# A change to a kernel

A Trainium2 kernel in raw Bass. Each change is traced through the code before it is run; then its result is given, and at the end why.

## The inputs

From the reference program:

~~~python
kernel_name = 'mk_seq_preln_d1_jaxref_r8_72e79f'
~~~

The reference program's inputs, by name, type and shape:

~~~text
L0_attn_x: float32 [2, 1024, 128]
L0_attn_W_attn: float32 [128, 384]
L0_attn_b_attn: float32 [384]
L0_attn_W_proj: float32 [128, 128]
L0_attn_b_proj: float32 [128]
L0_ffn_Wg: float32 [8, 128]
L0_ffn_W1: float32 [8, 512, 128]
L0_ffn_b1: float32 [8, 512]
L0_ffn_Wo: float32 [128, 256]
L0_ffn_bo: float32 [128]
~~~

## The kernel

This version passes the check below. Parts that the changes do not touch are left out, as marked.

~~~python
import concourse.bass as bass
from concourse import mybir
from contextlib import ExitStack
F32 = mybir.dt.float32
F32R = mybir.dt.float32r
U32 = mybir.dt.uint32
ALU = mybir.AluOpType
ACT = mybir.ActivationFunctionType
AX = mybir.AxisListType
P = 128
B, T, C = 2, 1024, 128
H, DH = 16, 8
WIN, POOLED, LEVELS = 64, 8, 4
NB = T // WIN
GH = 4
NG = H // GH
UNITS = B * NG
LK = LEVELS * POOLED
TT = T // P
SLOTS = 3
HR = GH * DH
VC = HR + GH
SR = SLOTS * HR
E, HID = 8, 256
TOPK = 2
LN_EPS, GATE_EPS = 1e-5, 1e-9
QSCALE = 1.0 / float(DH) ** 0.5
PAD = WIN
C_IDENT = 0
C_BAND = C_IDENT + P
C_POOLW = C_BAND + WIN
C_DEN = C_POOLW + 1
C_IOTA = C_DEN + GH
C_SPREAD = C_IOTA + E
C_HEAD = C_SPREAD + P
C_COLS = C_HEAD + GH
def shape_constants(np):
    c = np.zeros((P, C_COLS), np.float32)
    c[:, C_IDENT:C_IDENT + P] = np.eye(P)
    key, qry = np.arange(P)[:, None], np.arange(WIN)[None, :]
    c[:, C_BAND:C_BAND + WIN] = np.where((key > qry) & (key <= qry + WIN), np.finfo(np.float32).max, 0.0)
    weight = POOLED * 2.0 ** ((np.arange(P) % LK) // POOLED)
    c[:, C_POOLW] = weight
    for j in range(GH):
        c[j * LK:(j + 1) * LK, C_DEN + j] = weight[:LK]
    c[:, C_IOTA:C_IOTA + E] = np.arange(E)
    c[0:H, C_SPREAD:C_SPREAD + C] = np.arange(C)[None, :] // DH == np.arange(H)[:, None]
    for r in range(SR + 2 * GH):
        c[r, C_HEAD + r % GH] = 1.0
    return c
def weights_by_input(np, inputs):
    def paired(w, bias):
        rows = np.array(w, np.float32)
        rows[C - 1] = bias
        last = np.array(np.broadcast_to(w[C - 1], w.shape), np.float32)
        last[C - 1] = 0.0
        return rows, last
    def by_row(w):
        w = np.array(w, np.float32)
        for t in range(2):
            part = w[..., t * C:(t + 1) * C]
            part[...] = part.reshape(part.shape[:-1] + (NG, GH, DH)).swapaxes(-1, -2).reshape(part.shape).copy()
        return w
    wqkv, wqkv_last = paired(by_row(inputs["L0_attn_W_attn"]), by_row(inputs["L0_attn_b_attn"]))
    w1, w1_last = paired(np.asarray(inputs["L0_ffn_W1"]).transpose(2, 0, 1).reshape(C, E * 2 * HID), np.asarray(inputs["L0_ffn_b1"]).reshape(-1))
    wg, wg_last = paired(np.asarray(inputs["L0_ffn_Wg"]).T, 0.0)
    wo = np.asarray(inputs["L0_ffn_Wo"]).T.reshape(2, P, C).transpose(1, 0, 2)
    return {
        "x": inputs["L0_attn_x"], "wqkv": np.stack([wqkv, wqkv_last], 1), "w_proj": inputs["L0_attn_W_proj"], "b_proj": inputs["L0_attn_b_proj"],
        "wg": np.stack([wg, wg_last], 1), "w1": np.stack([w1.reshape(C, E, 2 * HID), w1_last.reshape(C, E, 2 * HID)], 2), "wo": wo,
        "b_o": inputs["L0_ffn_bo"], "shape_constants": shape_constants(np),
    }
GENERAL = {"xT", "qk", "kp", "v", "pv", "guard", "shiftT", "spread", "proj", "x2T", "gatelog", "hidT", "y"}
ACT_LAST = {"v", "hidT"}
ACT_FIRST = {"xT", "qk", "kp", "x2T"}
LAG = 3
GUARD_AT = [2, 0, 0, 5, 3, 1, 0]
HEADS_AT = {(u, (5 if u == NG - 1 else 6) + j): [(u + 2, j)] for u in range(UNITS - 2) if u + 2 != NG for j in range(GH)}
HEADS_AT.update({(NG - 1, 0): [(NG, 0), (NG, 1)], (NG - 1, 1): [(NG, 2), (NG, 3)]})
HEADS_BY_DVE = [("heads", 0, 2), ("heads", 0, 3)]
SPU = 2 + NB // 2
def schedule():
# ... lines 83 to 87 left out
    def mask():
        s.append(("mask",) + unmasked.pop(0))
    def attend():
        u, k = local.pop(0)
        s.append(("out", u, k))
        if k % 4 == 1:
            s.extend(norms)
            norms.clear()
        if k % 4 == 3:
            norms.append(("values", u, k // 4))
        if k == NB // 2 - 1:
            norms.append(("norm", u))
# ... lines 100 to 113 left out
    for u in range(UNITS):
# ... lines 115 to 133 left out
        if u % NG == NG - 1:
            mask()
            while local:
                if len(local) == 1 and u == NG - 1:
                    s.append(("pv", 1))
                attend()
            if u == UNITS - 1:
                s += norms + [("gate", 0, 3)]
            norms.clear()
    beside = {
        (0, 4): [("rden", 1)], (1, 4): [("spread", 1, 0), ("spread", 1, 1)], (3, 1): [("proj", 1, 0)],
        (3, 3): [("stat2", 1, 0)], (3, 5): [("proj", 1, 1)], (4, 2): [("stat2", 1, 1)], (4, 6): [("apply2", 1, 0)],
        (4, 7): [("apply2", 1, 1)], (5, 2): [("x2T", 1, 0)], (5, 4): [("x2T", 1, 1)], (6, 0): [("gatelog", 1, 0)],
# ... lines 147 to 149 left out
    for t in range(B * TT):
        for e in range(E):
            s.append(("hidden", t, e))
            s += beside.get((t, e), [])
            if t and e == 5:
                s.append(("hidT", t - 1))
            if t and e == 7:
                s.append(("y", t - 1))
    return s + [("hidT", B * TT - 1), ("y", B * TT - 1)]
SCHEDULE = schedule()
GEN = [s for s in SCHEDULE if s[0] in GENERAL]
GEN_AT = {s: n for n, s in enumerate(GEN)}
GEN_BANKS = 3
SCORE_BANKS = 3
HID_BANKS = 5
P_RING = 5
SIG_RING, TMP_RING = 3, 5
LAST_BY_PE = 2
LAST_EXPERTS = [(B * TT - 1, e) for e in range(E - LAST_BY_PE, E)]
STAGES = 3
LN_TILES = TT // 2
def build(nc, x_d, wqkv_d, wproj_d, bproj_d, wg_d, w1_d, wo_d, bo_d, const_d, out_d):
    ctx = ExitStack()
    with ctx:
        def sb(name, shape, dt=F32):
            return ctx.enter_context(nc.sbuf_tensor(name, shape, dt))
        def sem(name):
            return ctx.enter_context(nc.semaphore(name))
        const = sb("const", [P, C_COLS])
        ident = const[:, C_IDENT:C_IDENT + P]
        band = const[:, C_BAND:C_BAND + WIN]
        xres = sb("xres", [P, B * TT, C])
        xnorm = sb("xnorm", [P, B * TT, C])
        attT = sb("attT", [P, T])
        denom = sb("denom", [P, T])
        wqkv = attT[:, 0:6 * C].rearrange("p (n c) -> p n c", n=2)
        wqkv_hi = sb("wqkv_hi", [P, 3 * C], F32R)
        wqkv_lo = sb("wqkv_lo", [P, 3 * C], F32R)
        dcomp = sb("dcomp", [P, P])
# ... lines 189 to 194 left out
        pool_sum = [sb(f"pool_sum{l}", [P, T // (POOLED << l)]) for l in range(LEVELS)]
        xpool = sb("xpool", [P, NB, LEVELS, POOLED])
        xpool_hi = sb("xpool_hi", [P, NB, LK], F32R)
        xpool_lo = sb("xpool_lo", [P, NB, LK], F32R)
        arena = sb("arena", [P, 4, T], F32R)
        q_hi, q_lo, k_hi, k_lo = (arena[:, n, :] for n in range(4))
        kpool_hi = sb("kpool_hi", [P, NB * LK], F32R)
        kpool_lo = sb("kpool_lo", [P, NB * LK], F32R)
        vwin = sb("vwin", [P, NB, C])
        vpool = sb("vpool", [P, NB, NG, VC])
        qst = [sb(f"qst{i}", [P, T], F32R) for i in range(2)]
        qmk = [sb(f"qmk{i}", [P, GH, T], F32R) for i in range(2)]
# ... lines 207 to 209 left out
        vaug = [sb(f"vaug{i}", [P, NB // 2, GH, VC]) for i in range(2)]
        work = sb("work", [P, P_RING * 512 + 2 * NB * WIN])
        prob = [work[:, i * 512:(i + 1) * 512].rearrange("p (c j q) -> p c j q", c=2, j=GH) for i in range(P_RING)]
        probp = [work[:, P_RING * 512 + i * T:P_RING * 512 + (i + 1) * T].rearrange("p (c q) -> p c q", q=WIN) for i in range(2)]
# ... lines 214 to 223 left out
        w1_stage = [sb("w1_stage", [P, 2, 2 * HID]), sb("w1_stage2", [P, 2, 2 * HID]), xnorm[:, 0:TT, :].rearrange("p (n t) c -> p n (t c)", n=2)]
        w1T_hi = qmk[0][:, :, :].rearrange("p a (b n) -> p (a b) n", b=2)
        w1T_lo = arena[:, :, :].rearrange("p a (b n) -> p (a b) n", b=2)
        woT = sb("woT", [P, 2, C])
# ... lines 228 to 230 left out
        x2T = [(xT_hi, xT_lo), (kst[0], kst[1])]
        glog = sb("glog", [P, TT, E])
        gtop = sb("gtop", [P, TT, 8])
        gidx = sb("gidx", [P, TT, 8], U32)
        gidx_f = sb("gidx_f", [P, TT, TOPK])
        gexp = sb("gexp", [P, TT, E])
        gsel = sb("gsel", [P, 2, TT, E])
        gsum = sb("gsum", [P, 4, TT])
        comb = sb("comb", [P, B * TT, E])
        csum = sb("csum", [P, B * TT])
        ring = [work[:, i * HID:(i + 1) * HID] for i in range(SIG_RING + TMP_RING + 4)]
        sig, gtmp = ring[0:SIG_RING], ring[SIG_RING:SIG_RING + TMP_RING]
        gacc = ring[SIG_RING + TMP_RING:SIG_RING + TMP_RING + 2]
        hidT = [r.rearrange("p (a q) -> p a q", a=2) for r in ring[SIG_RING + TMP_RING + 2:]]
        ybias = sb("ybias", [P, C])
        yout = [sb(f"yout{i}", [P, C]) for i in range(2)]
        bank = [ctx.enter_context(nc.psum_tensor(f"bank{i}", [P, 512], F32)) for i in range(8)]
        def gen_bank(step):
            return bank[5 + GEN_AT[step] % GEN_BANKS]
        x_in = [sem(f"x_in{b}") for b in range(3)]
        const_in, wqkv_in, late_in = sem("const_in"), sem("wqkv_in"), sem("late_in")
        w1_in = [sem(f"w1_in{i}") for i in range(STAGES)]
        mask_done = sem("mask_done")
        xt_ready = sem("xt_ready")
        den_in, rden_ready, rden_in = sem("den_in"), sem("rden_ready"), sem("rden_in")
        zero_ready = sem("zero_ready")
        ones_ready = sem("ones_ready")
        heads_ready = sem("heads_ready")
        wqkv_ready = sem("wqkv_ready")
        gen_full = sem("gen_full")
        gen_hi = sem("gen_hi")
        gen_dve = sem("gen_dve")
        gen_act = sem("gen_act")
        veps_ready, rstd_ready, nmr_ready = sem("veps_ready"), sem("rstd_ready"), sem("nmr_ready")
        xn_ready, ln2_ready = sem("xn_ready"), sem("ln2_ready")
        xb_ready = sem("xb_ready")
        pool_ready = sem("pool_ready")
        shift_ready = sem("shift_ready")
        qst_in = [sem(f"qst_in{i}") for i in range(2)]
        kst_in = [sem(f"kst_in{i}") for i in range(2)]
        qmk_in = [sem(f"qmk_in{i}") for i in range(2)]
        pv_act = sem("pv_act")
        pkm_ready = sem("pkm_ready")
        shift_in = [sem(f"shift_in{i}") for i in range(2)]
        pks_in = sem("pks_in")
        score_full, exp_done, out_done, norm_done, vaug_ready = (sem(n) for n in ("score_full", "exp_done", "out_done", "norm_done", "vaug_ready"))
        w1_whole, w1_high, w1_ready = sem("w1_whole"), sem("w1_high"), sem("w1_ready")
        wg_ready = sem("wg_ready")
        gsub_ready, gexp_ready = sem("gsub_ready"), sem("gexp_ready")
        hid_full, sig_done, hid_done, acc_done = (sem(n) for n in ("hid_full", "sig_done", "hid_done", "acc_done"))
        out_sent = [sem(f"out_sent{i}") for i in range(2)]
        dve_step, pool_step = sem("dve_step"), sem("pool_step")
        def wait_gen_done(eng, step):
            kind = step[0] in ACT_LAST
            n = sum((s[0] in ACT_LAST) == kind for s in GEN[:GEN_AT[step] + 1])
            eng.wait_ge(gen_act if kind else gen_dve, n)
        def wait_gen_full(eng, step):
            eng.wait_ge(gen_full, GEN_AT[step] + 1)
        def wait_gen_hi(eng, step):
            eng.wait_ge(gen_hi, sum(s[0] in ACT_FIRST for s in GEN[:GEN_AT[step] + 1]))
        def wait_unit_loads(eng, u, *sems):
            for pair, n in sems:
                eng.wait_ge(pair[u % 2], 16 * n * (u // 2 + 1))
        def pv_part(eng, bk, ci, j):
            src = slice(ci * LK, (ci + 1) * LK)
            out = vpool[j * LK:(j + 1) * LK, ci:NB:4, :, j * DH:(j + 1) * DH]
            val = bk[src, :].rearrange("p (c g x) -> p c g x", c=4, g=NG)[:, :, :, j * DH:(j + 1) * DH]
            weight = const[src, C_POOLW:C_POOLW + 1]
            if ci >= 2:
                return eng.activation(out, val, ACT.Copy, scale=weight)
            return eng.tensor_scalar(out, val, weight, None, ALU.mult)
        def head_columns(eng, u, j):
            eng.wait_ge(pks_in, 48 * (u + 1))
            if u >= 2:
                eng.wait_ge(score_full, (u - 2) * SPU + 2)
            out = pkm[u % 2][0:SR, :, j, :]
            src = pks[:, :].bitcast(F32).rearrange("p (c k) -> p c k", k=LK)
            mine = const[0:SR, C_HEAD + j:C_HEAD + j + 1]
            if ("heads", u, j) in HEADS_BY_DVE:
                eng.tensor_scalar(out, src, mine, None, ALU.mult).then_inc(pkm_ready, 1)
            else:
                eng.activation(out, src, ACT.Copy, scale=mine).then_inc(pkm_ready, 1)
        PV_PARTS = [(ci, j) for ci in range(2) for j in range(GH)]
        QST, KST, QMK, SHIFT = (qst_in, 3), (kst_in, 3), (qmk_in, 4), (shift_in, 2)
        block = ctx.enter_context(nc.Block())
        @block.sync
        def _(sp):
            xv = x_d.rearrange("b (t p) c -> b p t c", p=P)
            sp.dma_start(xres[:, 0:TT // 2, :], xv[0, :, 0:TT // 2, :]).then_inc(x_in[0], 16)
            sp.dma_start(xres[:, TT // 2:TT, :], xv[0, :, TT // 2:TT, :]).then_inc(x_in[1], 16)
            sp.dma_start(const[:, :], const_d).then_inc(const_in, 16)
            sp.dma_start(xres[:, TT:2 * TT, :], xv[1]).then_inc(x_in[2], 16)
            sp.dma_start(wproj[:, :], wproj_d).then_inc(late_in, 16)
# ... lines 324 to 327 left out
            def move(dst, src):
                return sp.dma_start(dst.bitcast(F32), src.bitcast(F32))
            def load_w1(n):
                sp.dma_start(w1_stage[n % STAGES][:, :, :], w1_d[:, n]).then_inc(w1_in[n % STAGES], 16)
            def load_queries(u):
                b, g, s = u // NG, u % NG, u % 2
                rows = slice(g * HR, (g + 1) * HR)
                wait_gen_done(sp, ("qk", b, 0, 1))
                if u >= 2:
                    sp.wait_ge(score_full, (u - 2) * SPU + 2)
                    wait_unit_loads(sp, u - 2, QMK)
                for n, src in enumerate((q_hi, q_hi, q_lo)):
                    move(qst[s][n * HR:(n + 1) * HR, :], src[rows, :]).then_inc(qst_in[s], 16)
            def load_pooled(u):
                b, g, s = u // NG, u % NG, u % 2
                rows = slice(g * HR, (g + 1) * HR)
                if u:
                    sp.wait_ge(pkm_ready, GH * u)
                wait_gen_done(sp, ("kp", b))
                for n, src in enumerate((kpool_hi, kpool_lo, kpool_hi)):
                    move(pks[n * HR:(n + 1) * HR, :], src[rows, :]).then_inc(pks_in, 16)
            def load_stacks(u):
                load_queries(u)
                load_pooled(u)
            def load_keys(u):
                g, s = u % NG, u % 2
                rows = slice(g * HR, (g + 1) * HR)
                wait_gen_done(sp, ("qk", u // NG, 1, 1))
                if u >= 2:
                    sp.wait_ge(score_full, (u - 1) * SPU)
                for n, src in enumerate((k_hi, k_lo, k_hi)):
                    move(kst[s][n * HR:(n + 1) * HR, PAD:], src[rows, :]).then_inc(kst_in[s], 16)
            def load_head_queries(u):
                s = u % 2
                wait_unit_loads(sp, u, QST)
                if u < 2:
                    sp.wait_ge(zero_ready, 2 * u + 2)
                for j in range(GH):
                    move(qmk[s][j:SR:GH, j, :], qst[s][j:SR:GH, :]).then_inc(qmk_in[s], 16)
            def load_local(u):
                load_keys(u)
                load_head_queries(u)
            def load_shift(u):
                s = u % 2
                wait_gen_done(sp, ("shiftT", u))
                move(qmk[s][SR:SR + 2, :, :], nshiftT[:, :]).then_inc(shift_in[s], 16)
                move(qst[s][SR:SR + 2 * GH, :], nshiftT[:, :]).then_inc(shift_in[s], 16)
            def load_denominators(b):
                sp.wait_ge(norm_done, NG * (b + 1))
                for g in range(NG):
                    sp.dma_start(dcomp[g * HR:(g + 1) * HR, :], denom[g * HR:g * HR + GH, :]).then_inc(den_in, 16)
            def load_reciprocals(b):
                sp.wait_ge(rden_ready, b + 1)
                sp.dma_start(rden, dcomp[:, :]).then_inc(rden_in, 16)
# ... lines 382 to 420 left out
        def _(gp):
            steps = [0]
            def then(ins):
                steps[0] += 1
                ins.then_inc(pool_step, 1)
                gp.wait_ge(pool_step, steps[0])
            then(gp.memset(nhalf[:, :], -0.5))
            def rstd_of(n):
                cols = slice(LN_TILES * (n % 2), LN_TILES * (n % 2 + 1))
                gp.wait_ge(veps_ready, n + 1)
                gp.tensor_tensor(rstd[:, cols], veps[:, cols], nhalf[:, cols], ALU.pow).then_inc(rstd_ready, 1)
                if n >= 2 * B:
                    gp.wait_ge(rstd_ready, n + 1)
                    then(gp.tensor_tensor(nmr[:, cols], mv[:, cols, 0], rstd[:, cols], ALU.mult))
                    gp.tensor_scalar(nmr[:, cols], nmr[:, cols], -1.0, None, ALU.mult).then_inc(nmr_ready, 1)
            def add_bproj(b):
                gp.wait_ge(xn_ready, 2 * (b + 1))
                gp.wait_ge(late_in, 80)
                gp.tensor_tensor(xres[:, b * TT:(b + 1) * TT, :], xres[:, b * TT:(b + 1) * TT, :],
                                 bproj_b[:, :].unsqueeze(1).broadcast_to([P, TT, C]), ALU.add).then_inc(xb_ready, 1)
            def values_of(hu):
                u, h = hu // 2, hu % 2
                b, g = u // NG, u % NG
# ... lines 444 to 446 left out
                if hu >= 2:
                    gp.wait_ge(out_done, 4 * (hu - 1))
                half = NB // 2
                for j in range(GH):
# ... lines 451 to 453 left out
            def blank_keys(i):
                then(gp.memset(kst[i][:, 0:PAD].bitcast(F32), 0.0))
                gp.memset(kst[i][SR:SR + 2, :].bitcast(F32), 1.0).then_inc(zero_ready, 1)
                gp.wait_ge(zero_ready, 2 * i + 1)
            def blank_queries(i):
                gp.memset(qmk[i][:, :, :].bitcast(F32), 0.0).then_inc(zero_ready, 1)
                gp.wait_ge(zero_ready, 2 * i + 2)
            gp.memset(xnorm[:, :, C - 1:C], 1.0).then_inc(ones_ready, 1)
# ... lines 462 to 478 left out
            def whole_w1(n):
                st = w1_stage[n % STAGES]
                gp.wait_ge(w1_in[n % STAGES], 16 * (n // STAGES + 1))
                gp.tensor_tensor(st[:, 0, :], st[:, 0, :], st[:, 1, :], ALU.subtract).then_inc(w1_whole, 1)
# ... lines 483 to 506 left out
        def _(act):
# ... lines 508 to 514 left out
            for step in SCHEDULE:
# ... lines 516 to 536 left out
                elif kind == "v":
                    _, b, n = step
                    wait_gen_full(act, step)
                    if b:
                        act.wait_ge(vaug_ready, UNITS)
                    full = gen_bank(step)[:, :].rearrange("p (w c) -> p w c", w=4)
                    act.activation(vwin[:, 8 * n + 1:8 * n + 8:2, :], full, ACT.Copy)
                    act.activation(vwin[WIN:P, 8 * n:8 * n + 7:2, :], full[0:WIN], ACT.Copy)
                    k = 4 if n == 0 else 3
                    act.activation(vwin[0:WIN, 8 * n + 2:8 * n + 2 * k + 1:2, :], full[WIN:P, 0:k, :], ACT.Copy).then_inc(gen_act, 1)
                elif kind == "w1":
                    n = step[1]
# ... lines 549 to 572 left out
                elif kind == "score":
                    _, u, i = step
                    act.wait_ge(score_full, sc + 1)
                    if i < 2:
                        if u >= 2:
                            act.wait_ge(out_done, 8 * (u - 1))
                        act.activation(probp[u % 2][:, 8 * i:8 * (i + 1), :],
                                       bank[sc % SCORE_BANKS][:, :].rearrange("p (c q) -> p c q", q=WIN), ACT.Exp).then_inc(exp_done, 1)
                    else:
                        if lo >= P_RING:
                            act.wait_ge(out_done, lo - P_RING + 1)
                        act.activation(prob[lo % P_RING][:, :, :, :],
                                       bank[sc % SCORE_BANKS][:, :].rearrange("p (c j q) -> p c j q", c=2, j=GH), ACT.Exp).then_inc(exp_done, 1)
                        lo += 1
                    sc += 1
                elif kind == "norm":
# ... lines 589 to 594 left out
                    for e in range(2):
                        blocks = ob[:, :].rearrange("p (k q) -> p k q", q=WIN)
                        act.activation(by_parity[0][g * HR:(g + 1) * HR, :, e, :], blocks[64 * e:64 * e + HR], ACT.Copy)
                        ins = act.activation(by_parity[1][g * HR:g * HR + GH, :, e, :], blocks[64 * e + HR:64 * e + VC], ACT.Copy)
                    ins.then_inc(norm_done, 1)
                elif kind == "gate" and step[2] == 0:
                    act.wait_ge(gsub_ready, step[1] + 1)
                    act.activation(gexp[:, :, :], gexp[:, :, :], ACT.Exp).then_inc(gexp_ready, 1)
                elif kind == "hidden":
                    act.wait_ge(hid_full, hn + 1)
                    if hn == 0:
                        act.wait_ge(out_done, 8 * UNITS)
                    if hn >= SIG_RING:
                        act.wait_ge(hid_done, hn - SIG_RING + 1)
                    act.activation(sig[hn % SIG_RING][:, :], bank[hn % HID_BANKS][:, HID:2 * HID], ACT.Sigmoid).then_inc(sig_done, 1)
                    hn += 1
                elif kind == "hidT":
# ... lines 612 to 618 left out
        def _(dve):
            steps = [0]
            def then(ins):
                steps[0] += 1
                ins.then_inc(dve_step, 1)
                dve.wait_ge(dve_step, steps[0])
            def statistics(tiles):
                done = lns[0] - 1
                if done > 0:
                    dve.wait_ge(xn_ready, min(done, 2 * B))
                if done > 2 * B:
                    dve.wait_ge(ln2_ready, done - 2 * B)
                o = LN_TILES * (lns[0] % 2)
                for i, t in enumerate(tiles):
# ... lines 633 to 639 left out
            def normalise(tiles):
                o = LN_TILES * (lns[1] % 2)
                lns[1] += 1
                dve.wait_ge(rstd_ready, lns[1])
                for i, t in enumerate(tiles):
                    ins = dve.tensor_scalar(xnorm[:, t, 0:C - 1], xres[:, t, 0:C - 1], mv[:, o + i, 0:1], rstd[:, o + i:o + i + 1], ALU.subtract, ALU.mult)
                return ins
            def tiles_of(b, n):
                return range(b * TT + 4 * n, b * TT + 4 * n + 4)
            lns = [0, 0]
            def weights():
                dve.wait_ge(wqkv_in, 16)
                then(dve.tensor_tensor(wqkv[:, 0, :], wqkv[:, 0, :], wqkv[:, 1, :], ALU.subtract))
                then(dve.tensor_copy(wqkv_hi[:, :], wqkv[:, 0, :]))
                dve.tensor_tensor(wqkv_lo[:, :], wqkv[:, 0, :], wqkv_hi[:, :].bitcast(F32), ALU.subtract).then_inc(wqkv_ready, 1)
            def weight_columns():
                then(dve.tensor_copy(vpool[:, :, :, HR:VC].rearrange("p c g d -> p (c g) d"),
                                     const[:, C_DEN:C_DEN + GH].unsqueeze(1).broadcast_to([P, NB * NG, GH])))
            def gate(b, part):
                tiles = slice(b * TT, (b + 1) * TT)
                if part == 0:
                    wait_gen_done(dve, ("gatelog", b, 3))
                    for t in range(TT):
                        ins = dve.max(gtop[:, t, :], glog[:, t, :])
                    then(ins)
                    dve.tensor_tensor(gexp[:, :, :], glog[:, :, :], gtop[:, :, 0:1].broadcast_to([P, TT, E]), ALU.subtract).then_inc(gsub_ready, 1)
                if part == 1:
                    for t in range(TT):
                        ins = dve.max_index(gidx[:, t, :], gtop[:, t, :], glog[:, t, :])
                    then(ins)
                    then(dve.tensor_copy(gidx_f[:, :, :], gidx[:, :, 0:TOPK]))
                    for k in range(TOPK):
                        ins = dve.tensor_tensor(gsel[:, k, :, :], gidx_f[:, :, k:k + 1].broadcast_to([P, TT, E]),
                                                const[:, C_IOTA:C_IOTA + E].unsqueeze(1).broadcast_to([P, TT, E]), ALU.is_equal)
                    then(ins)
                if part == 2:
                    dve.wait_ge(gexp_ready, b + 1)
                    then(dve.tensor_reduce(gsum[:, 0, :], gexp[:, :, :], AX.X, ALU.add))
                    then(dve.reciprocal(gsum[:, 1, :], gsum[:, 0, :]))
                    dve.tensor_tensor(gexp[:, :, :], gexp[:, :, :], gsum[:, 1, :].unsqueeze(2).broadcast_to([P, TT, E]), ALU.mult)
                    then(dve.tensor_tensor(gsel[:, 0, :, :], gsel[:, 0, :, :], gsel[:, 1, :, :], ALU.add))
                    then(dve.tensor_tensor(gexp[:, :, :], gexp[:, :, :], gsel[:, 0, :, :], ALU.mult))
                if part == 3:
                    then(dve.tensor_reduce(gsum[:, 2, :], gexp[:, :, :], AX.X, ALU.add))
                    then(dve.tensor_scalar(gsum[:, 2, :], gsum[:, 2, :], GATE_EPS, None, ALU.add))
                    then(dve.reciprocal(gsum[:, 3, :], gsum[:, 2, :]))
                    then(dve.tensor_tensor(comb[:, tiles, :], gexp[:, :, :], gsum[:, 3, :].unsqueeze(2).broadcast_to([P, TT, E]), ALU.mult))
                    then(dve.tensor_reduce(csum[:, tiles], comb[:, tiles, :], AX.X, ALU.add))
            dve.memset(xT_hi[:, 0:PAD].bitcast(F32), 0.0)
            dve.memset(xT_lo[:, 0:PAD].bitcast(F32), 0.0)
            dve.memset(vpool[:, :, :, 0:HR].rearrange("p c g d -> p (c g) d"), 0.0)
            then(dve.memset(xpool[:, :, :, :], 0.0))
            hn = lo = 0
            for step in SCHEDULE:
                kind = step[0]
                if kind in GENERAL and kind not in ACT_LAST:
                    bk = gen_bank(step)
                    (wait_gen_hi if kind in ACT_FIRST else wait_gen_full)(dve, step)
                if kind == "weights":
                    weights()
                elif kind == "weight columns":
                    weight_columns()
                elif kind == "stat":
                    _, b, n = step
                    dve.wait_ge(x_in[n if b == 0 else 2], 16)
                    statistics(tiles_of(b, n))
                elif kind == "apply":
                    normalise(tiles_of(*step[1:])).then_inc(xn_ready, 1)
                elif kind == "xT":
                    _, b, n = step
                    if b:
# ... lines 711 to 715 left out
                elif kind == "pool":
                    wait_gen_done(dve, ("xT", step[1], 1))
                    for l in range(1, LEVELS):
                        pair = pool_sum[l - 1][:, :].rearrange("p (a two) -> p a two", two=2)
# ... lines 720 to 738 left out
                elif kind == "pv":
# ... lines 740 to 745 left out
                    pv_part(dve, bk, *PV_PARTS[-1]).then_inc(gen_dve, 1)
                elif kind == "guard":
                    _, u, m = step
                    if u and m == 0:
                        dve.wait_ge(shift_ready, u)
                    sc = bk[:, :].rearrange("p (i c j l k) -> p i c j l k", i=2, c=2, l=LEVELS, k=POOLED)
# ... lines 752 to 754 left out
                    mx = lmax[:, 2 * m:2 * m + 2, :, 0]
                    dve.tensor_reduce(mx[0:WIN, :, :], sc[0:WIN, :, 0, :, 0, :], AX.X, ALU.max)
                    dve.tensor_reduce(mx[WIN:P, :, :], sc[WIN:P, :, 1, :, 0, :], AX.X, ALU.max).then_inc(gen_dve, 1)
                elif kind == "shift":
                    u = step[1]
                    wait_gen_done(dve, ("guard", u, 3))
                    if u:
                        wait_gen_full(dve, ("shiftT", u - 1))
                    then(dve.tensor_reduce(nshift[:, :, :].rearrange("p j i -> p i j"), lmax[:, :, :, :], AX.X, ALU.min, negate=True))
                    then(dve.tensor_copy(nshift_parts[:, 0, :, :], nshift[:, :, :]))
                    dve.tensor_tensor(nshift_parts[:, 1, :, :], nshift[:, :, :], nshift_parts[:, 0, :, :].bitcast(F32), ALU.subtract)\
                       .then_inc(shift_ready, 1)
                elif kind == "shiftT":
                    u = step[1]
                    if u:
                        wait_unit_loads(dve, u - 1, SHIFT)
                    dve.tensor_copy(nshiftT[:, :], bk[0:2 * GH * TT, 0:P]).then_inc(gen_dve, 1)
                elif step in HEADS_BY_DVE:
                    head_columns(dve, *step[1:])
                elif kind == "mask":
                    _, u, k = step
                    dve.wait_ge(exp_done, u * SPU + 2 + k + 1)
                    dve.tensor_tensor(prob[lo % P_RING][:, :, :, :].rearrange("p c j q -> p (c j) q"),
                                      prob[lo % P_RING][:, :, :, :].rearrange("p c j q -> p (c j) q"),
                                      band.unsqueeze(1).broadcast_to([P, 2 * GH, WIN]), ALU.min).then_inc(mask_done, 1)
                    lo += 1
                elif kind == "rden":
                    dve.wait_ge(den_in, 16 * NG * (step[1] + 1))
                    dve.reciprocal(dcomp[:, :], dcomp[:, :]).then_inc(rden_ready, 1)
                elif kind == "spread":
                    _, b, h = step
                    cols = slice(512 * h, 512 * (h + 1))
                    dve.wait_ge(norm_done, NG * (b + 1))
                    dve.tensor_tensor(attT[:, cols], attT[:, cols], bk[:, :], ALU.mult).then_inc(gen_dve, 1)
                elif kind == "proj":
                    _, b, n = step
                    tiles = slice(b * TT + 4 * n, b * TT + 4 * n + 4)
                    dve.wait_ge(xb_ready, b + 1)
                    dve.tensor_tensor(xres[:, tiles, :], xres[:, tiles, :], bk[:, :].rearrange("p (t c) -> p t c", t=4), ALU.add)\
                       .then_inc(gen_dve, 1)
# ... lines 795 to 798 left out
                elif kind == "w1":
                    n = step[1]
                    if n == 0:
                        wait_unit_loads(dve, UNITS - 1, QST, KST)
                        wait_unit_loads(dve, UNITS - 2, QST, KST)
                    dve.wait_ge(w1_high, n + 1)
                    dve.tensor_tensor(w1T_lo[:, n, :], w1_stage[n % STAGES][:, 0, :], w1T_hi[:, n, :].bitcast(F32), ALU.subtract).then_inc(w1_ready, 1)
# ... lines 806 to 819 left out
                elif kind == "hidden":
                    _, t, e = step
                    dve.wait_ge(sig_done, hn + 1)
                    if e == 0:
                        if t >= 2:
                            wait_gen_full(dve, ("hidT", t - 2))
                        dst = gacc[t % 2]
                    else:
                        m = t * (E - 1) + e - 1
                        if m >= TMP_RING:
                            dve.wait_ge(acc_done, m - TMP_RING + 1)
                        dst = gtmp[m % TMP_RING]
                    dve.scalar_tensor_tensor(dst[:, :], bank[hn % HID_BANKS][:, 0:HID], comb[:, t, e:e + 1], sig[hn % SIG_RING][:, :],
                                             ALU.mult, ALU.mult).then_inc(hid_done, 1)
                    hn += 1
                elif kind == "y":
                    t = step[1]
                    if t >= 2:
                        dve.wait_ge(out_sent[t % 2], 16 * (t // 2))
                    if t:
                        wait_gen_done(dve, ("y", t - 1))
                    then(dve.scalar_tensor_tensor(ybias[:, :], bo_b[:, :], csum[:, t:t + 1], xres[:, t, :], ALU.mult, ALU.add))
                    dve.tensor_tensor(yout[t % 2][:, :], ybias[:, :], bk[:, 0:C], ALU.add).then_inc(gen_dve, 1)
        @block.tensor
        def _(pe):
            def split3(out, lhs, rhs, start=True, stop=True):
                pe.matmul(out, lhs[0], rhs[0], start=start, stop=False)
                pe.matmul(out, lhs[0], rhs[1], start=False, stop=False)
                return pe.matmul(out, lhs[1], rhs[0], start=False, stop=stop)
            wq, wk, wv = (tuple(w[:, t * C:(t + 1) * C] for w in (wqkv_hi, wqkv_lo)) for t in range(3))
            sc = lo = hn = 0
            for step in SCHEDULE:
                kind = step[0]
                if kind in GENERAL:
                    bk = gen_bank(step)
                    n = GEN_AT[step]
                    if n >= GEN_BANKS:
                        wait_gen_done(pe, GEN[n - GEN_BANKS])
                if kind == "xT":
                    _, b, n = step
                    pe.wait_ge(xn_ready, 2 * b + n + 1)
                    if b == n == 0:
                        pe.wait_ge(const_in, 16)
                        pe.wait_ge(ones_ready, 1)
                    for i in range(4):
                        ins = pe.transpose(bk[:, i * P:(i + 1) * P], xnorm[:, b * TT + 4 * n + i, :], ident)
                elif kind == "qk":
                    _, b, t, n = step
                    pe.wait_ge(wqkv_ready, 1)
                    pe.wait_ge(xt_ready, 2 * b + n + 1)
                    cols = slice(PAD + 512 * n, PAD + 512 * (n + 1))
                    ins = split3(bk[:, :], (wq, wk)[t], (xT_hi[:, cols], xT_lo[:, cols]))
                elif kind == "kp":
                    pe.wait_ge(pool_ready, step[1] + 1)
                    ins = split3(bk[:, :], wk, tuple(x[:, :, :].rearrange("p c k -> p (c k)") for x in (xpool_hi, xpool_lo)))
# ... lines 875 to 901 left out
                elif kind == "proj":
                    _, b, n = step
                    wait_gen_done(pe, ("spread", b, n))
                    pe.wait_ge(late_in, 80)
                    for i in range(4):
# ... lines 907 to 920 left out
                elif kind == "hidT":
# ... lines 922 to 926 left out
                    else:
                        pe.wait_ge(hid_done, E * B * TT)
                        rest = [gtmp[(t * (E - 1) + e - 1) % TMP_RING] for _, e in LAST_EXPERTS]
                        for i in range(2):
                            for k, src in enumerate(rest):
                                ins = pe.matmul(bk[:, i * P:(i + 1) * P], src[:, i * P:(i + 1) * P], ident, start=(i == k == 0), stop=False)
                        pe.wait_ge(acc_done, (E - 1) * (t + 1) - LAST_BY_PE)
                        for i in range(2):
                            ins = pe.matmul(bk[:, i * P:(i + 1) * P], gacc[t % 2][:, i * P:(i + 1) * P], ident, start=False, stop=(i == 1))
                elif kind == "y":
                    t = step[1]
# ... lines 938 to 942 left out
                elif kind == "score":
                    _, u, i = step
                    s = u % 2
                    out = bank[sc % SCORE_BANKS]
                    if sc >= SCORE_BANKS:
                        pe.wait_ge(exp_done, sc - SCORE_BANKS + 1)
                    if i == 0:
                        pe.wait_ge(heads_ready, min(u, 1) + 1)
                        wait_unit_loads(pe, u, SHIFT)
                    if i < 2:
                        for k in range(8):
                            c = 8 * i + k
                            ins = pe.matmul(out[:, k * WIN:(k + 1) * WIN], pkm[s][0:SR + 2 * GH, c, :, :].rearrange("p j k -> p (j k)"),
                                            qst[s][0:SR + 2 * GH, c * WIN:(c + 1) * WIN], start=True, stop=True)
                    else:
                        if i == 2:
                            wait_unit_loads(pe, u, KST, QMK)
                        for k in range(2):
                            c = 2 * (i - 2) + k
                            ins = pe.matmul(out[:, k * 256:(k + 1) * 256], kst[s][0:SR + 2, c * WIN:c * WIN + P],
                                            qmk[s][0:SR + 2, :, c * WIN:(c + 1) * WIN], start=True, stop=True)
                    ins.then_inc(score_full, 1)
                    sc += 1
                elif kind == "out":
                    _, u, k = step
                    hu = 2 * u + k // 4
                    ob = bank[3 + u % 2]
                    pe.wait_ge(mask_done, lo + 1)
                    if k % 4 == 0:
                        pe.wait_ge(vaug_ready, hu + 1)
                    if k == 0 and u >= 2:
                        pe.wait_ge(norm_done, u - 1)
                    if k == 0 and u % NG == 0:
                        wait_gen_done(pe, ("pv", u // NG))
                    o = [ob[64 * e:64 * e + VC, k * WIN:(k + 1) * WIN] for e in range(2)]
                    for j in range(GH):
                        for e in range(2):
                            pe.matmul(o[e], vaug[hu % 2][:, (2 * k + e) % 8, j, :], prob[lo % P_RING][:, e, j, :], start=(j == 0), stop=False)
                    for e in range(2):
                        c = 2 * k + e
                        ins = pe.matmul(o[e], vpool[:, c, u % NG, :], probp[u % 2][:, c, :], start=False, stop=True)
                    ins.then_inc(out_done, 1)
                    lo += 1
                elif kind == "hidden":
                    _, t, e = step
                    b = t // TT
                    if hn >= HID_BANKS:
                        pe.wait_ge(hid_done, hn - HID_BANKS + 1)
                    elif hn == 0:
                        pe.wait_ge(exp_done, UNITS * SPU)
                    elif hn == SCORE_BANKS:
                        pe.wait_ge(norm_done, UNITS)
                    if hn == 0:
                        pe.wait_ge(w1_ready, E)
                    if e == 0 and t % TT == 0:
                        wait_gen_done(pe, ("x2T", b, 1))
                    rows = slice(PAD + (t % TT) * P, PAD + (t % TT + 1) * P)
                    ins = split3(bank[hn % HID_BANKS][:, :], tuple(x[:, rows] for x in x2T[b]), (w1T_hi[:, e, :], w1T_lo[:, e, :]))
                    ins.then_inc(hid_full, 1)
                    hn += 1
                if kind in GENERAL:
                    ins.then_inc(gen_full, 1)
def kernel(**inputs):
    import numpy as np
    import concourse.bacc as bacc
    from concourse.bass_utils import run_bass_kernel_spmd
    nc = bacc.Bacc("TRN2", target_bir_lowering=False, num_devices=1)
    arrays, args = {}, []
    for name, a in weights_by_input(np, inputs).items():
        arrays[name] = np.ascontiguousarray(a)
        args.append(nc.dram_tensor(name, arrays[name].shape, mybir.dt.from_np(arrays[name].dtype), kind="ExternalInput").ap())
    args.append(nc.dram_tensor("out", (B, T, C), F32, kind="ExternalOutput").ap())
# ... lines 1015 to 1018 left out
~~~

## The check

Each version is built for the chip and then run in the instruction-level simulator with its race detector on. The run must end, and the outputs must be finite and agree with the reference within bounds. A version can fail by a data race, a semaphore race, a deadlock, NaN or inf, wrong values, a read of memory that it has not written, or a refusal by the build. The simulator fills memory that was never written with NaN and refuses most reads of bytes that still belong to an earlier tile.

## Change 1, to the kernel above

~~~diff
--- before.py
+++ after.py
@@ -33,12 +33,14 @@
 C_IOTA = C_DEN + GH
 C_SPREAD = C_IOTA + E
 C_HEAD = C_SPREAD + P
-C_COLS = C_HEAD + GH
+C_BARRED = C_HEAD + GH
+C_COLS = C_BARRED + WIN
 def shape_constants(np):
     c = np.zeros((P, C_COLS), np.float32)
     c[:, C_IDENT:C_IDENT + P] = np.eye(P)
     key, qry = np.arange(P)[:, None], np.arange(WIN)[None, :]
     c[:, C_BAND:C_BAND + WIN] = np.where((key > qry) & (key <= qry + WIN), np.finfo(np.float32).max, 0.0)
+    c[:, C_BARRED:C_BARRED + WIN] = np.where((key > qry) & (key <= qry + WIN), 0.0, -2.0 ** 127)
     weight = POOLED * 2.0 ** ((np.arange(P) % LK) // POOLED)
     c[:, C_POOLW] = weight
     for j in range(GH):
@@ -167,6 +169,12 @@
 LAST_BY_PE = 2
 LAST_EXPERTS = [(B * TT - 1, e) for e in range(E - LAST_BY_PE, E)]
 STAGES = 3
+MASK_BY_PE = (1, 3, 5, 7)
+STILL = {("xT", 0, 0): 14, ("xT", 0, 1): 10, ("kp", 0): 8, ("guard", 0, 0): 10, ("shiftT", 0): 4, ("score", 0, 0): 6}
+STILL.update({("shiftT", u): 4 for u in range(1, UNITS)})
+STILL.update({("guard", u, 0): 2 for u in range(1, UNITS)})
+STILL.update({("score", u, 0): 2 for u in range(1, UNITS)})
+STILL[("spread", 0, 0)] = 4
 LN_TILES = TT // 2
 def build(nc, x_d, wqkv_d, wproj_d, bproj_d, wg_d, w1_d, wo_d, bo_d, const_d, out_d):
     ctx = ExitStack()
@@ -243,6 +251,9 @@
         gacc = ring[SIG_RING + TMP_RING:SIG_RING + TMP_RING + 2]
         hidT = [r.rearrange("p (a q) -> p a q", a=2) for r in ring[SIG_RING + TMP_RING + 2:]]
         ybias = sb("ybias", [P, C])
+        still = sb("still", [P, 512], F32R)
+        ident_r = sb("ident_r", [P, P], F32R)
+        bar = sb("bar", [P, WIN], F32R)[:, :]
         yout = [sb(f"yout{i}", [P, C]) for i in range(2)]
         bank = [ctx.enter_context(nc.psum_tensor(f"bank{i}", [P, 512], F32)) for i in range(8)]
         def gen_bank(step):
@@ -251,6 +262,7 @@
         const_in, wqkv_in, late_in = sem("const_in"), sem("wqkv_in"), sem("late_in")
         w1_in = [sem(f"w1_in{i}") for i in range(STAGES)]
         mask_done = sem("mask_done")
+        still_ready, bar_ready = sem("still_ready"), sem("bar_ready")
         xt_ready = sem("xt_ready")
         den_in, rden_ready, rden_in = sem("den_in"), sem("rden_ready"), sem("rden_in")
         zero_ready = sem("zero_ready")
@@ -284,6 +296,13 @@
             kind = step[0] in ACT_LAST
             n = sum((s[0] in ACT_LAST) == kind for s in GEN[:GEN_AT[step] + 1])
             eng.wait_ge(gen_act if kind else gen_dve, n)
+        def barred_by_pe(lo):
+            return lo % (NB // 2) in MASK_BY_PE
+        def wait_prob(eng, lo):
+            if barred_by_pe(lo):
+                eng.wait_ge(exp_done, lo // (NB // 2) * SPU + 2 + lo % (NB // 2) + 1)
+            else:
+                eng.wait_ge(mask_done, sum(not barred_by_pe(k) for k in range(lo + 1)))
         def wait_gen_full(eng, step):
             eng.wait_ge(gen_full, GEN_AT[step] + 1)
         def wait_gen_hi(eng, step):
@@ -653,6 +672,8 @@
                 then(dve.tensor_copy(wqkv_hi[:, :], wqkv[:, 0, :]))
                 dve.tensor_tensor(wqkv_lo[:, :], wqkv[:, 0, :], wqkv_hi[:, :].bitcast(F32), ALU.subtract).then_inc(wqkv_ready, 1)
             def weight_columns():
+                dve.tensor_copy(ident_r[:, :], ident)
+                dve.tensor_copy(bar, const[:, C_BARRED:C_BARRED + WIN]).then_inc(bar_ready, 1)
                 then(dve.tensor_copy(vpool[:, :, :, HR:VC].rearrange("p c g d -> p (c g) d"),
                                      const[:, C_DEN:C_DEN + GH].unsqueeze(1).broadcast_to([P, NB * NG, GH])))
             def gate(b, part):
@@ -685,6 +706,7 @@
                     then(dve.reciprocal(gsum[:, 3, :], gsum[:, 2, :]))
                     then(dve.tensor_tensor(comb[:, tiles, :], gexp[:, :, :], gsum[:, 3, :].unsqueeze(2).broadcast_to([P, TT, E]), ALU.mult))
                     then(dve.tensor_reduce(csum[:, tiles], comb[:, tiles, :], AX.X, ALU.add))
+            dve.memset(still[:, :].bitcast(F32), 0.0).then_inc(still_ready, 1)
             dve.memset(xT_hi[:, 0:PAD].bitcast(F32), 0.0)
             dve.memset(xT_lo[:, 0:PAD].bitcast(F32), 0.0)
             dve.memset(vpool[:, :, :, 0:HR].rearrange("p c g d -> p (c g) d"), 0.0)
@@ -773,10 +795,10 @@
                     head_columns(dve, *step[1:])
                 elif kind == "mask":
                     _, u, k = step
-                    dve.wait_ge(exp_done, u * SPU + 2 + k + 1)
-                    dve.tensor_tensor(prob[lo % P_RING][:, :, :, :].rearrange("p c j q -> p (c j) q"),
-                                      prob[lo % P_RING][:, :, :, :].rearrange("p c j q -> p (c j) q"),
-                                      band.unsqueeze(1).broadcast_to([P, 2 * GH, WIN]), ALU.min).then_inc(mask_done, 1)
+                    if not barred_by_pe(lo):
+                        dve.wait_ge(exp_done, u * SPU + 2 + k + 1)
+                        tile = prob[lo % P_RING][:, :, :, :].rearrange("p c j q -> p (c j) q")
+                        dve.tensor_tensor(tile, tile, band.unsqueeze(1).broadcast_to([P, 2 * GH, WIN]), ALU.min).then_inc(mask_done, 1)
                     lo += 1
                 elif kind == "rden":
                     dve.wait_ge(den_in, 16 * NG * (step[1] + 1))
@@ -847,9 +869,18 @@
                 pe.matmul(out, lhs[0], rhs[1], start=False, stop=False)
                 return pe.matmul(out, lhs[1], rhs[0], start=False, stop=stop)
             wq, wk, wv = (tuple(w[:, t * C:(t + 1) * C] for w in (wqkv_hi, wqkv_lo)) for t in range(3))
+            def keep_streaming(times, done):
+                u = done // (NB // 2)
+                if u >= 2:
+                    pe.wait_ge(norm_done, u - 1)
+                for _ in range(times):
+                    pe.matmul(bank[3 + u % 2][:, :], still[:, 0:P], still[:, :], start=(done % (NB // 2) == 0), stop=False, skip_group_check=True)
+            pe.wait_ge(still_ready, 1)
             sc = lo = hn = 0
             for step in SCHEDULE:
                 kind = step[0]
+                if step in STILL:
+                    keep_streaming(STILL[step], lo)
                 if kind in GENERAL:
                     bk = gen_bank(step)
                     n = GEN_AT[step]
@@ -957,17 +988,22 @@
                     else:
                         if i == 2:
                             wait_unit_loads(pe, u, KST, QMK)
+                        barred = barred_by_pe(i - 2)
+                        if barred:
+                            if u == 0:
+                                pe.wait_ge(bar_ready, 1)
+                            pe.matmul(out[:, :], ident_r[:, :], bar.unsqueeze(1).broadcast_to([P, 2 * GH, WIN]), start=True, stop=False)
                         for k in range(2):
                             c = 2 * (i - 2) + k
                             ins = pe.matmul(out[:, k * 256:(k + 1) * 256], kst[s][0:SR + 2, c * WIN:c * WIN + P],
-                                            qmk[s][0:SR + 2, :, c * WIN:(c + 1) * WIN], start=True, stop=True)
+                                            qmk[s][0:SR + 2, :, c * WIN:(c + 1) * WIN], start=not barred, stop=(k == 1 or not barred))
                     ins.then_inc(score_full, 1)
                     sc += 1
                 elif kind == "out":
                     _, u, k = step
                     hu = 2 * u + k // 4
                     ob = bank[3 + u % 2]
-                    pe.wait_ge(mask_done, lo + 1)
+                    wait_prob(pe, lo)
                     if k % 4 == 0:
                         pe.wait_ge(vaug_ready, hu + 1)
                     if k == 0 and u >= 2:
~~~

### Trace

1. The diff, hunk by hunk.
 - Constants: `C_BARRED` adds 64 columns to `const`, holding 0 in the band and -2^127 outside.
 - Tables: `MASK_BY_PE` names k = 1, 3, 5, 7. `STILL` names steps and repeat counts.
 - SBUF: `still` [128,512], `ident_r` [128,128] and `bar` [128,64], all F32R.
 - Semaphores: `still_ready`, `bar_ready`.
 - Helpers: `barred_by_pe`, and `wait_prob`, which picks `exp_done` or `mask_done`.
 - VectorE: two copies in `weight_columns`, a memset of `still`, and a mask only for even k.
 - TensorE: `keep_streaming` into bank 3 + u%2, a bar matmul into score banks, and `wait_prob` in "out".

2. Constants and space. `np.where(..., 0.0, -2.0 ** 127)` is finite in fp32, and `C_COLS` sizes both the array and the tile, so the DMA shapes agree. Growth per partition is 256 + 2048 + 512 + 256 = 3072 bytes. The full total cannot be formed from the printed lines.

3. Who writes the new operands? `dve.memset(still[:, :].bitcast(F32), 0.0).then_inc(still_ready, 1)` covers all 512 columns, and TensorE begins with `pe.wait_ge(still_ready, 1)`. `ident_r` and `bar` are copied in that order, with the increment on `bar`. The Trainium skill's PSUM page describes VectorE's queue as strict FIFO, and the first bar matmul waits for `bar_ready` 1. The copies read `const`; the retained `C_DEN` copy follows them in the same function and also needs the constant DMA. The position of "weight columns" in the schedule is left out, so its order against that DMA is not settled further here.

4. Is the bar arithmetic right? For i = 3, k = 1, so `barred` is true. The bar matmul has K = 128 and M = 128, and its moving operand is 8 × 64 = 512 columns, one whole bank. It uses start=True and sets every bit. The two score matmuls then use start=False on columns 0-255 and 256-511, and add. In the band the result is score + 0. Outside it is near -1.7e38, whose Exp is 0. For i = 2, `barred` is false and both halves use start=True as before. The first bit clear there does no harm, because neither half is accumulated onto later. The bank reuse wait, `exp_done >= sc - 2`, precedes the bar matmul. This closes.

5. Do the mask counts agree? For lo = 0, `mask_done >= 1`. For lo = 1, `exp_done >= 0*10+2+1+1 = 4`: two pooled scores plus locals 0 and 1. For lo = 2, `mask_done >= 2`. For lo = 63, `exp_done >= 70+2+7+1 = 80`, the final value with SPU 10 and 8 units. VectorE still advances `lo` for skipped masks, so the ring slot matches. The ring reuse wait on `out_done` in ScalarE remains. The pooled `probp` is ready too, since each wait implies more than two exponentials of that unit. Both semaphores advance in queue order. No race appears here.

6. Does `keep_streaming` collide with ScalarE reading bank 3 or 4? With done = 16, u = 2 and the bank is 3. `pe.wait_ge(norm_done, 1)` means unit 0's copy is finished. With done = 8, u = 1 and the bank is 4, while norm 0 reads bank 3. With done = 13, bank 4 is being filled, and its norm cannot run until unit 1's outs end. At done = 56, u = 7 and the wait is 6, which comes from unit 5 and was already enqueued. No collision or cycle follows from these lines.

7. What do the dummy matmuls do to finished columns? The call is `start=(done % (NB // 2) == 0), stop=False`, over all 512 columns and 128 partitions. At done%8 = 0 it clears the bits and writes zeros over a bank already evacuated, which is harmless. At other counts it has start=False, and the outcome depends on the bits.

8. State of the bits after several outs. Out k writes columns 64k..64k+63, at partitions 0-35 for e = 0 and 64-99 for e = 1, with `start=(j == 0)`. The Trainium skill's PSUM page says that on trn2 such a start clears bits over the whole 2 KiB bank, on each 32-partition quadrant touched. Partitions 0-35 touch quadrants 0 and 1; 64-99 touch 2 and 3. After k = 0, columns 0-63 have bits set. Out k = 1 clears them, leaves the data, and sets columns 64-127. After k = 4, only columns 256-319 have bits set. Columns 0-255 hold finished results with clear bits.
 A start=False dummy adds 0 to columns 256-319, but overwrites columns 0-255 with 0, because a clear bit means overwrite. An initial dummy with start=True does not protect them, since each later out clears its bits again.

9. Does a STILL step fall at such a count? `STILL` has ("score", u, 0), ("guard", u, 0) and ("shiftT", u) for every later unit. The middle of `schedule` is left out. However, `LAG = 3`, and the explicit drain `while local:` stands only under `if u % NG == NG - 1`. Other units therefore appear to carry locals across the boundary. With three queued, ("score", 1, 0) comes at lo = 5, in bank 3, exactly the state of step 8. The next unit's guard and shiftT must also precede its scores, and so some likely fall amid the current unit's outs. The exact lo is unseen, but any lo%8 of at least 2 suffices. At lo%8 = 1 the only finished block still has its bits.

10. Can a later out restore the zeros? Out k = 5 writes only columns 320-383, and no instruction recomputes blocks 0-3. "norm" then copies all eight blocks: rows 0-31 to `attT`, and rows 32-35 to `denom`. The erased queries have numerator 0 and denominator 0.

11. Finite or not? `load_denominators` carries `denom` into `dcomp`, and "rden" does `dve.reciprocal(dcomp[:, :], dcomp[:, :])`. A zero denominator gives inf. The spread factor multiplies `attT` in "spread", so 0 × inf gives NaN, and a spread matmul containing zero weights does so too. GATE_EPS belongs to the gate and does not protect this denominator. Non-finite values therefore precede any finite comparison of the output.

12. Remaining place: the hand-over to "hidden". Banks 3 and 4 are first reused after `norm_done >= UNITS`, so no dummy of an earlier unit interferes. ScalarE still waits for all outs before overwriting `work`.

13. Weighing. Masking, waits and bank ownership close. The zero matmuls fail on the accumulation bits: adding zero is an addition only where the bit survives. The one reservation is the unprinted schedule positions, though the lag and the drain point strongly to partly filled banks. The forecast is erased denominators whose reciprocals are inf, becoming NaN.

Verdict before the run: it produces NaN or inf (chance of passing: 27 in 100).

### Result

The version produced NaN or inf.

~~~text
NonfiniteError: dcomp has 8192 nonfinite elements, 50%
~~~

## Trying a fix

Steps 8 to 11 found this fault: dummies with start=False overwrite finished columns of bank 3 or 4. The reported 8192 nonfinite elements are half of dcomp's 128 × 128, matching four erased blocks of eight on average. A repair must confine the dummies to columns whose outs are still to come.

~~~diff
--- before.py
+++ after.py
@@ -874,6 +874,7 @@
                 if u >= 2:
                     pe.wait_ge(norm_done, u - 1)
+                free = slice(done % (NB // 2) * WIN, NB // 2 * WIN)
                 for _ in range(times):
-                    pe.matmul(bank[3 + u % 2][:, :], still[:, 0:P], still[:, :], start=(done % (NB // 2) == 0), stop=False, skip_group_check=True)
+                    pe.matmul(bank[3 + u % 2][:, free], still[:, 0:P], still[:, free], start=True, stop=True, skip_group_check=True)
             pe.wait_ge(still_ready, 1)
             sc = lo = hn = 0
~~~

After k outs of a unit the dummies write only columns 64k to 511, which later outs replace with start at j = 0. Their own start clears bits over the bank but leaves finished data, onto which nothing accumulates. Slices stay between 64 and 512 columns; waits and space are unchanged. The remaining risk is a fault hidden behind the reciprocal: the odd-numbered masked blocks are also half of all blocks, though step 4 closes that arithmetic. Chance of passing: 88 in 100.

The patched version passed the check.

The slice keeps every dummy off the finished columns that "norm" has still to copy, and the pass bears out that these were the fault. The check is a simulator run and shows nothing of a chip. The patch cures the fault and gives up dummy width: 64 to 448 columns in a partly filled bank, not 512. The cause's "must confine" is too strong: dummies written to a free bank would spare the sums too. No other printed place shows the slip.

## Why change 1 failed

The Trainium skill's PSUM page gives the rule: a start clears the bits of the whole 2 KiB bank in the quadrants it touches, and a matmul without one overwrites wherever a bit is clear. Before the change, `start=(j == 0)` was safe because the matmuls without a start touched only the current block. By the page's trn2 measurements a chip would lose the same sums.

The trace in hindsight. The forecast was right. Step 8 decided it, and step 11 carried the zeros to the reciprocal, where the message stops.

Step 9 rests on left-out schedule lines. Its "comes at lo = 5" is conditional on three queued locals, and that the guard and shiftT steps "fall amid the current unit's outs" is inferred. The result fits 5, since four of eight blocks were lost on average, but the split over units is not printed. The patched version leaves the bar matmul, the mask counts and the new operands of steps 3 to 5 untouched, and it passed.

To carry over. When a matmul without a start is put onto PSUM columns that hold sums still needed, trace which of their bits survive each later start in that bank: on trn2 a start clears the bits of the whole bank in the quadrants it touches, and where a bit is clear the matmul overwrites instead of adding, even if all it brings is zero.
